# A change to a kernel

A Trainium2 kernel in Tile for eight cores. Each change is traced through the code before it is run; then its result is given, and at the end why.

## The inputs

From the reference program:

~~~python
kernel_name = 'mk_prb_d1_jaxref_r4_b65854'
~~~

The reference program's inputs, by name, type and shape, before any split over the cores:

~~~text
L0_attn_x: bfloat16 [2, 2048, 512]
L0_attn_in_proj_w: bfloat16 [2048, 512]
L0_attn_conv_w: bfloat16 [1024, 4]
L0_attn_conv_b: bfloat16 [1024]
L0_attn_x_proj_w: bfloat16 [1296, 1024]
L0_attn_dt_proj_w: bfloat16 [16, 16]
L0_attn_dt_proj_b: bfloat16 [16]
L0_attn_A_log: bfloat16 [16]
L0_attn_D: bfloat16 [16]
L0_attn_out_proj_w: bfloat16 [512, 1024]
L0_ffn_w1: bfloat16 [1408, 512]
L0_ffn_w2: bfloat16 [1408, 512]
L0_ffn_w3: bfloat16 [512, 1408]
~~~

## The kernel

This version passes the check below.

~~~python
import numpy as np
import ml_dtypes
from concourse import mybir
import concourse.bass as bass
BF = mybir.dt.bfloat16
F32 = mybir.dt.float32
AF = mybir.ActivationFunctionType
OP = mybir.AluOpType
PS = bass.MemoryType.PSUM
AX = mybir.AxisListType
def input_shard_spec():
    eight = (("core_a", "core_b", "hbm"), None)
    return {
        "L0_attn_in_proj_w": eight,
        "L0_ffn_w1": eight,
        "L0_ffn_w2": eight,
        "L0_ffn_w3": eight,
        "L0_attn_out_proj_w": eight,
    }
def _consts():
    bf = ml_dtypes.bfloat16
    k = np.arange(128)
    tri = (k[:, None] <= k[None, :]).astype(np.float32)
    cbf = np.concatenate([np.eye(128, dtype=np.float32), tri], axis=1).astype(bf)
    col = np.arange(2048) // 128
    r = np.arange(64)
    ind = np.where(((r % 32)[:, None] == col[None, :]) & (r % 32 < 16)[:, None], -1.0, 0.0).astype(bf)
    lsel = np.zeros((8, 512), np.float32)
    for e in range(2):
        for c in range(4):
            lsel[e * 4 + c, c * 128:(c + 1) * 128] = 1.0
    pc = np.zeros((8, 8), np.float32)
    for rank in range(8):
        q = rank % 4
        pc[rank, 0] = 1.0 if q > 0 else 0.0
        for j in range(3):
            pc[rank, 1 + j] = 0.0 if j < q else -30000.0
        pc[rank, 4] = 1.0 if q > 1 else 0.0
        pc[rank, 5] = 1.0 if q > 2 else 0.0
    return tri, cbf, ind, lsel.astype(bf), pc
def kernel(tc, ins, outs):
    nc = tc.nc
    out = outs[0].rearrange("b s d -> (b s) d")
    x = ins["L0_attn_x"].rearrange("b s d -> (b s) d")
    win, wxp = ins["L0_attn_in_proj_w"], ins["L0_attn_x_proj_w"]
    tri_d, cbf_d, ind_d, lsel_d, pc_d = (nc.inline_tensor(a, name=n) for a, n in zip(
        _consts(), ("k_tri", "k_cbf", "k_ind", "k_lsel", "k_pc")))
    stg = nc.dram_tensor("stg", [8, 128, 1056], BF)
    cst_d = nc.dram_tensor("cst_d", [2, 16, 512], BF)
    V, A, G, T, S = nc.vector, nc.scalar, nc.gpsimd, nc.tensor, nc.sync
    def heads(ap, n=8):
        return ap.rearrange("p (h q) -> p h q", h=n)
    def over(ap, n=8):
        return ap.unsqueeze(2).to_broadcast([128, n, 64])
    with (
        tc.tile_pool(name="P", bufs=1) as P,
        tc.tile_pool(name="W", bufs=2) as W,
        tc.tile_pool(name="mm", bufs=5, space=PS) as MM,
        tc.tile_pool(name="sm", bufs=3, space=PS) as SM,
    ):
        e_win = [P.tile([128, 8, 512], BF, name=f"e_win{i}", tag=f"t_win{i}") for i in range(2)]
        e_wx = P.tile([128, 8, 1024], BF, name="e_wx", tag="t_wx")
        e_wbc = P.tile([128, 8, 256], BF, name="e_wbc", tag="t_m3")
        e_w12 = P.tile([128, 8, 1408], BF, name="e_w12")
        e_w3o = P.tile([128, 8, 1216], BF, name="e_w3o")
        e_gam = P.tile([128, 8, 4], F32, name="e_gam")
        outg = nc.dram_tensor("outg", [4, 8, 128, 512], BF)
        shared = [e_win[0][:], e_win[1][:], e_wx[:], e_wbc[:], e_w12[:], e_w3o[:], e_gam[:], stg[:], outg[:]]
        with (
            tc.collective(replica_groups=[list(range(8))], shared_outs=shared, sems=12) as cc,
            tc.manual_schedule(engines={mybir.EngineType.PE, mybir.EngineType.Activation, mybir.EngineType.DVE,
                                        mybir.EngineType.Pool}),
        ):
            sems = list(cc.sems)
            def bcast(dst, src, acq=None, pat="R p f -> S p R f"):
                s = sems.pop(0)
                inc = cc.remote_dma_broadcast_einops(dst, src, remote_sem=s, repeat=pat)
                cc.wait_inc(s, inc, acquire=[dst if acq is None else acq])
            A.preload_act_table_set("natural_log_exp_and_others")
            pid = S.partition_id()
            natw = P.tile([128, 2, 512], BF, name="natw", tag="t_xd0")
            cbf = P.tile([128, 256], BF, name="cbf")
            ident, trib = cbf[:, 0:128], cbf[:, 128:256]
            A.dma_start(out=cbf[:], in_=cbf_d[:, :])
            A.dma_start(out=natw[:], in_=win.rearrange("(i p) d -> p i d", p=128))
            nat12 = P.tile([88, 4, 512], BF, name="nat12", tag="t_m0")
            nat3 = P.tile([64, 1408], BF, name="nat3")
            nato = P.tile([64, 1024], BF, name="nato")
            xt = P.tile([128, 5, 512], BF, name="xt")
            V.memset(xt[:, 4, :], 0.0)
            xr = x[bass.ds(pid * 512, 512), :].rearrange("(t p) d -> p t d", p=128)
            S.dma_start(out=xt[:, 0:2, :], in_=xr[:, 0:2])
            S.dma_start(out=xt[:, 2:4, :], in_=xr[:, 2:4])
            S.dma_start(out=xt[0:3, 4, :], in_=x[bass.ds((pid * 512 + 4093) % 4096, 3), :])
            pcb = P.tile([128, 8], F32, name="pcb")
            S.dma_start(out=pcb[:], in_=pc_d[bass.ds(pid, 1), :].to_broadcast([128, 8]))
            cwb = P.tile([128, 8, 4], BF, name="cwb")
            cbb = P.tile([128, 8], BF, name="cbb")
            S.dma_start(out=nat12[:, 0:2, :], in_=ins["L0_ffn_w1"].rearrange("(b p) d -> p b d", p=88))
            S.dma_start(out=nat12[:, 2:4, :], in_=ins["L0_ffn_w2"].rearrange("(b p) d -> p b d", p=88))
            with nc.allow_non_contiguous_dma(reason="small weights"):
                S.dma_start(out=cwb[:], in_=ins["L0_attn_conv_w"].rearrange("(m p) k -> p m k", p=128))
                S.dma_start(out=cbb[:], in_=ins["L0_attn_conv_b"][:].rearrange("(m p) -> p m", p=128))
            S.dma_start(out=nat3[:], in_=ins["L0_ffn_w3"][:, :])
            natx = P.tile([128, 1024], BF, name="natx", tag="t_f0")
            natbc = P.tile([32, 1024], BF, name="natbc", tag="t_f2")
            S.dma_start(out=natbc[:], in_=wxp[bass.ds(pid * 32 + 1040, 32), :])
            S.dma_start(out=natx[:], in_=wxp[bass.ds(pid * 128, 128), :])
            wdt = P.tile([16, 1024], BF, name="wdt")
            dtwT = P.tile([16, 16], BF, name="dtwT")
            rows = P.tile([128, 48], BF, name="rows")
            with nc.allow_non_contiguous_dma(reason="small weights"):
                S.dma_start(out=wdt[:], in_=wxp[1024:1040, :])
                S.dma_start(out=dtwT[:], in_=ins["L0_attn_dt_proj_w"].rearrange("h r -> r h"))
            for i, nm in enumerate(("L0_attn_dt_proj_b", "L0_attn_A_log", "L0_attn_D")):
                S.dma_start(out=rows[:, i * 16:(i + 1) * 16], in_=ins[nm][:].partition_broadcast(128))
            S.dma_start(out=nato[:], in_=ins["L0_attn_out_proj_w"][:, :])
            tri = P.tile([128, 128], F32, name="tri")
            S.dma_start(out=tri[:], in_=tri_d[:, :])
            ones = P.tile([128, 128], F32, name="ones")
            V.memset(ones[:], 1.0)
            rx = P.tile([72, 2048], BF, name="rx")
            S.dma_start(out=rx[0:64, :], in_=ind_d[:, :])
            lx = P.tile([72, 512], BF, name="lx")
            V.memset(lx[:], 0.0)
            S.dma_start(out=lx[64:72, :], in_=lsel_d[:, :])
            gs = P.tile([128, 4], F32, name="gs")
            V.memset(gs[:], 0.0)
            junk = P.tile([88, 1408], BF, name="junk", tag="t_xd2")
            for i in range(2):
                pt = SM.tile([128, 512], BF, name="pt", tag="s")
                for kt in range(4):
                    T.transpose(pt[:, kt * 128:(kt + 1) * 128], natw[:, i, kt * 128:(kt + 1) * 128], ident)
                mw = P.tile([128, 512], BF, name=f"mw{i}")
                A.copy(mw[:], pt[:])
                bcast(e_win[i][:], mw[:])
            st = P.tile([128, 5, 6], F32, name="st")
            mv = P.tile([128, 5, 2], F32, name="mv")
            rstd = P.tile([128, 5], F32, name="rstd")
            xn = P.tile([128, 5, 512], BF, name="xn", tag="t_m2")
            xT = P.tile([128, 4, 512], BF, name="xT")
            xTh = P.tile([128, 4, 4], BF, name="xTh")
            def ln(lo, hi):
                for t in range(lo, hi):
                    V.bn_stats(out=st[:, t, :], in_=xt[:, t, :])
                for t in range(lo, hi):
                    V.bn_aggr(out=mv[:, t, :], in_=st[:, t, :])
                V.tensor_scalar(rstd[:, lo:hi], mv[:, lo:hi, 1], 1e-5, None, OP.add)
                A.activation(rstd[:, lo:hi], rstd[:, lo:hi], AF.Ln)
                A.activation(rstd[:, lo:hi], rstd[:, lo:hi], AF.Exp, scale=-0.5)
            def xnorm(t):
                V.tensor_scalar(xn[:, t, :], xt[:, t, :], mv[:, t, 0:1], rstd[:, t:t + 1], OP.subtract, OP.mult)
            def xtrans(hf):
                pt = SM.tile([128, 4, 256], BF, name="pt", tag="s")
                for t in range(2):
                    for kt in range(4):
                        T.transpose(pt[:, kt, t * 128:(t + 1) * 128],
                                    xn[:, hf * 2 + t, kt * 128:(kt + 1) * 128], ident)
                return pt
            def gpart(i):
                if i < 2:
                    A.activation(junk[:, 0:1024].rearrange("p (a b) -> p a b", a=2), nat12[:, 2 * i:2 * i + 2, :],
                                 AF.Abs, accum_out=gs[0:88, i:i + 1])
                else:
                    A.activation(junk[0:64, :], nat3[:], AF.Abs, accum_out=gs[0:64, 2:3])
            ln(0, 4)
            xnorm(0)
            xnorm(1)
            p0 = xtrans(0)
            xnorm(2)
            xnorm(3)
            V.tensor_copy(xT[:, :, 0:256], p0[:])
            p1 = xtrans(1)
            A.copy(xT[:, :, 256:512], p1[:])
            V.bn_stats(out=st[:, 4, :], in_=xt[:, 4, :])
            V.bn_aggr(out=mv[:, 4, :], in_=st[:, 4, :])
            V.tensor_scalar(rstd[:, 4:5], mv[:, 4:5, 1], 1e-5, None, OP.add)
            A.activation(rstd[:, 4:5], rstd[:, 4:5], AF.Ln)
            A.activation(rstd[:, 4:5], rstd[:, 4:5], AF.Exp, scale=-0.5)
            gpart(0)
            gpart(1)
            V.tensor_scalar(rstd[:, 4:5], rstd[:, 4:5], pcb[:, 0:1], None, OP.mult)
            xnorm(4)
            pt = SM.tile([128, 4, 4], BF, name="pt", tag="s")
            for kt in range(4):
                T.transpose(pt[:, kt, :], xn[0:4, 4, kt * 128:(kt + 1) * 128], ident[0:4, 0:4])
            V.tensor_copy(xTh[:], pt[:])
            cw = P.tile([128, 8, 4], F32, name="cw")
            cb = P.tile([128, 8], F32, name="cb")
            rowf = P.tile([128, 48], F32, name="rowf")
            V.tensor_copy(cw[:], cwb[:])
            V.tensor_copy(cb[:], cbb[:])
            def wi(z, m, kt):
                return e_win[m % 2][:, z * 4 + m // 2, kt * 128:(kt + 1) * 128]
            xb = P.tile([128, 8, 520], BF, name="xb", tag="t_m1")
            xbr = P.tile([128, 8, 512], BF, name="xbr", tag="t_xbr")
            sz = P.tile([128, 8, 512], BF, name="sz")
            dtW = P.tile([128, 8, 16], BF, name="dtW")
            mwx = P.tile([128, 8, 128], BF, name="mwx", tag="t_f1")
            mwbc = P.tile([128, 32, 8], BF, name="mwbc")
            conv = []
            def halo(par):
                ph = SM.tile([128, 4, 4], F32, name="ph", tag="s")
                for i in range(4):
                    for kt in range(4):
                        T.matmul(ph[:, i, :], lhsT=wi(0, 2 * i + par, kt), rhs=xTh[:, kt, :], start=kt == 0, stop=kt == 3)
                V.tensor_copy(xb[:, par:8:2, 1:4], ph[:, :, 0:3])
            def in_x(m):
                pm = MM.tile([128, 512], F32, name="pm", tag="m")
                for kt in range(4):
                    T.matmul(pm[:], lhsT=wi(0, m, kt), rhs=xT[:, kt, :], start=kt == 0, stop=kt == 3)
                A.copy(xb[:, m, 4:516], pm[:])
                t3 = W.tile([128, 512], BF, name="t3", tag="b1k", bufs=8)
                A.activation(t3[:], pm[:], AF.Identity, scale=cw[:, m, 3:4], bias=cb[:, m:m + 1])
                tk = []
                for k in range(3):
                    t_ = W.tile([128, 512], BF, name=f"t{k}", tag="b1k", bufs=8)
                    V.tensor_scalar(t_[:], xb[:, m, 1 + k:513 + k], cw[:, m, k:k + 1], None, OP.mult)
                    tk.append(t_)
                V.tensor_tensor(tk[0][:], tk[0][:], tk[1][:], OP.add)
                V.tensor_tensor(tk[2][:], tk[2][:], t3[:], OP.add)
                V.tensor_tensor(tk[0][:], tk[0][:], tk[2][:], OP.add)
                conv.append((m, tk[0]))
            def silu_x():
                m, t_ = conv.pop(0)
                A.activation(xbr[:, m, :], t_[:], AF.Silu)
            def in_z(m):
                pm = MM.tile([128, 512], F32, name="pm", tag="m")
                for kt in range(4):
                    T.matmul(pm[:], lhsT=wi(1, m, kt), rhs=xT[:, kt, :], start=kt == 0, stop=kt == 3)
                A.activation(sz[:, m, :], pm[:], AF.Silu)
            halo(0)
            A.preload_act_table_set("silu_and_others")
            in_x(0)
            in_x(2)
            gpart(2)
            bcast(e_gam[:], gs[:])
            silu_x()
            in_x(4)
            silu_x()
            in_x(6)
            silu_x()
            pt = SM.tile([128, 8, 32], BF, name="pt", tag="s")
            for kt in range(8):
                T.transpose(pt[:, kt, :], natbc[:, kt * 128:(kt + 1) * 128], ident[0:32, 0:32])
            A.copy(mwbc[:].rearrange("p i k -> p k i"), pt[:])
            bcast(e_wbc[:], mwbc[:].rearrange("p a b -> p (a b)"))
            halo(1)
            in_x(1)
            silu_x()
            pt = SM.tile([128, 8, 128], BF, name="pt", tag="s")
            for kt in range(8):
                T.transpose(pt[:, kt, :], natx[:, kt * 128:(kt + 1) * 128], ident)
            A.copy(mwx[:], pt[:])
            bcast(e_wx[:], mwx[:].rearrange("p a b -> p (a b)"))
            in_x(3)
            silu_x()
            in_x(5)
            silu_x()
            in_x(7)
            silu_x()
            V.tensor_copy(rowf[:], rows[:])
            in_z(0)
            silu_x()
            in_z(2)
            pw = SM.tile([128, 8, 16], F32, name="pw", tag="s")
            for kt in range(8):
                T.matmul(pw[:, kt, :], lhsT=wdt[:, kt * 128:(kt + 1) * 128], rhs=dtwT[:], start=True, stop=True)
            V.tensor_copy(dtW[:], pw[:])
            gsum = P.tile([128, 4], F32, name="gsum")
            thr = P.tile([128, 4], F32, name="thr")
            nthr = P.tile([128, 4], F32, name="nthr")
            V.tensor_reduce(gsum[:], e_gam[:].rearrange("p r k -> p k r"), AX.X, OP.add)
            pg = SM.tile([128, 4], F32, name="pg", tag="s")
            T.matmul(pg[:], lhsT=ones[:], rhs=gsum[:], start=True, stop=True)
            V.tensor_scalar(thr[:], pg[:], 1.0 / 720896.0, 1e-8, OP.mult, OP.add)
            V.tensor_scalar(nthr[:], thr[:], -0.5, None, OP.mult)
            V.tensor_scalar(thr[:], thr[:], 0.5, None, OP.mult)
            in_z(4)
            in_z(6)
            in_z(1)
            in_z(3)
            qt = P.tile([88, 3456], BF, name="qt", tag="t_win1")
            q12 = qt[:, 0:2048].rearrange("p (a b) -> p a b", a=4)
            q3 = qt[0:64, 2048:3456]
            Drow = P.tile([128, 1024], BF, name="Drow")
            for i in range(2):
                q_, w_ = q12[:, 2 * i:2 * i + 2, :], nat12[:, 2 * i:2 * i + 2, :]
                V.tensor_scalar(q_, w_, thr[0:88, i:i + 1], None, OP.is_gt)
                V.scalar_tensor_tensor(q_, w_, nthr[0:88, i:i + 1], q_, OP.is_lt, OP.subtract)
            G.tensor_scalar(q3, nat3[:], thr[0:64, 2:3], None, OP.is_gt)
            G.tensor_copy(heads(Drow[:], 16), over(rowf[:, 32:48], 16))
            in_z(5)
            in_z(7)
            def quant12():
                mw12 = P.tile([128, 16, 4, 2, 11], BF, name="mw12", tag="t_m3")
                for hf in range(2):
                    pt = SM.tile([128, 2, 352], BF, name="pt", tag="s")
                    for k in range(2):
                        kt = hf * 2 + k
                        for a in range(4):
                            T.transpose(pt[:, k, a * 88:(a + 1) * 88], q12[:, a, kt * 128:(kt + 1) * 128],
                                        ident[0:88, 0:88])
                        V.tensor_scalar(mw12[:, :, kt].rearrange("p i w j -> p w i j"),
                                        pt[:, k, :].rearrange("p (w i j) -> p w i j", w=2, i=16), -1.0, None, OP.mult)
                bcast(e_w12[:], mw12[:].rearrange("p a b c d -> p (a b c d)"))
            def quant3():
                V.scalar_tensor_tensor(q3, nat3[:], nthr[0:64, 2:3], q3, OP.is_lt, OP.subtract)
                mw3o = P.tile([128, 19, 64], BF, name="mw3o", tag="t_m1")
                q3v = q3.rearrange("p (h j) -> p j h", j=11)
                pt = SM.tile([128, 8, 64], BF, name="pt", tag="s")
                for j in range(8):
                    T.transpose(pt[:, j, :], nato[:, j * 128:(j + 1) * 128], ident[0:64, 0:64])
                A.copy(mw3o[:, 11:19, :], pt[:])
                pt = SM.tile([128, 11, 64], BF, name="pt", tag="s")
                for j in range(11):
                    T.transpose(pt[:, j, :], q3v[:, j], ident[0:64, 0:64])
                V.tensor_scalar(mw3o[:, 0:11, :], pt[:], -0.5, None, OP.mult)
                bcast(e_w3o[:], mw3o[:].rearrange("p a b -> p (a b)"))
            wxv = e_wx[:].rearrange("p r (k c) -> p r k c", k=8)
            wbcv = e_wbc[:].rearrange("p r (i k) -> p (r i) k", k=8)
            kord = (0, 2, 4, 6, 1, 3, 5, 7)
            pd = SM.tile([128, 4, 16], F32, name="pd", tag="s")
            for t in range(4):
                for kt in kord:
                    T.matmul(pd[:, t, :], lhsT=xbr[:, kt, t * 128:(t + 1) * 128], rhs=dtW[:, kt, :],
                             start=kt == 0, stop=kt == 7)
            v = P.tile([128, 4, 16], F32, name="v")
            V.tensor_tensor(v[:], pd[:], rowf[:, 0:16].unsqueeze(1).to_broadcast([128, 4, 16]), OP.add)
            av = P.tile([128, 4, 16], F32, name="av")
            nA = P.tile([128, 16], F32, name="nA")
            A.preload_act_table_set("natural_log_exp_and_others")
            A.activation(nA[:], rowf[:, 16:32], AF.Exp)
            A.activation(av[:], v[:], AF.Abs)
            A.activation(av[:], av[:], AF.Exp, scale=-1.0)
            A.activation(av[:], av[:], AF.Ln, bias=1.0)
            dt = P.tile([128, 4, 16], F32, name="dt")
            V.scalar_tensor_tensor(dt[:], v[:], 0.0, av[:], OP.max, OP.add)
            a_ = P.tile([128, 4, 16], F32, name="a_")
            V.scalar_tensor_tensor(a_[:], dt[:], -1.0, nA[:].unsqueeze(1).to_broadcast([128, 4, 16]), OP.mult, OP.mult)
            bc = []
            for i in range(2):
                pm = MM.tile([128, 512], F32, name="pm", tag="m")
                for kt in kord:
                    T.matmul(pm[:], lhsT=wbcv[:, i * 128:(i + 1) * 128, kt], rhs=xbr[:, kt, :],
                             start=kt == 0, stop=kt == 7)
                t_ = P.tile([128, 512], BF, name=f"bc{i}")
                A.copy(t_[:], pm[:])
                bc.append(t_)
            BT, CT = bc
            Xdt, Xw, DX, F, M = [], [], [], [None], []
            def x_proj(t):
                xd = P.tile([128, 1024], BF, name=f"xd{t}", tag=f"t_xd{t}")
                xw = P.tile([128, 1024], BF, name=f"xw{t}", tag=f"t_xw{t}")
                dx = P.tile([128, 1024], BF, name=f"dx{t}")
                for g in range(2):
                    gs_ = slice(g * 512, (g + 1) * 512)
                    pm = MM.tile([128, 512], F32, name="pm", tag="m")
                    for kt in range(8):
                        T.matmul(pm[:], lhsT=xbr[:, kt, t * 128:(t + 1) * 128], rhs=wxv[:, 4 * g:4 * g + 4, kt, :],
                                 start=kt == 0, stop=kt == 7)
                    xp = W.tile([128, 512], BF, name="xp", tag="b1k", bufs=8)
                    A.copy(xp[:], pm[:])
                    hs = slice(t * 16 + 8 * g, t * 16 + 8 * g + 8)
                    V.tensor_tensor(heads(xw[:, gs_]), heads(pm[:]), over(wdt_[:, hs]), OP.mult)
                    V.tensor_tensor(heads(xd[:, gs_]), heads(pm[:]), over(dt[:, t, 8 * g:8 * g + 8]), OP.mult)
                    G.tensor_tensor(dx[:, gs_], xp[:], Drow[:, gs_], OP.mult)
                Xdt.append(xd)
                Xw.append(xw)
                DX.append(dx)
            def state(c):
                dst = msg[:, 0:1024] if c == 3 else P.tile([128, 1024], BF, name=f"F{c + 1}", tag=f"t_f{c}")[:]
                for g in range(2):
                    gs_ = slice(g * 512, (g + 1) * 512)
                    pm = MM.tile([128, 512], F32, name="pm", tag="m")
                    T.matmul(pm[:], lhsT=Btok[:, c, :], rhs=Xw[c][:, gs_], start=True, stop=True)
                    if c == 0:
                        A.copy(dst[:, gs_], pm[:])
                    else:
                        tmp = W.tile([128, 512], F32, name="ftmp", tag="f2k", bufs=6)
                        G.tensor_tensor(heads(tmp[:]), heads(F[c][:, gs_]), over(dch[:, c, 8 * g:8 * g + 8]), OP.mult)
                        V.tensor_tensor(dst[:, gs_], tmp[:], pm[:], OP.add)
                F.append(dst)
            def scores(i):
                c, g = divmod(i, 4)
                if g == 0:
                    M.append(P.tile([128, 2048], BF, name=f"M{c}", tag=f"t_m{(0, 2, 3, 1)[c]}"))
                gs_ = slice(g * 512, (g + 1) * 512)
                pm = MM.tile([128, 512], F32, name="pm", tag="m")
                T.matmul(pm[:], lhsT=lx[:, c * 128:(c + 1) * 128], rhs=rx[:, gs_], start=True, stop=True)
                r_ = W.tile([128, 512], F32, name="r_", tag="f2k", bufs=6)
                A.activation(r_[:], pm[:], AF.Relu, scale=-1.0)
                l_ = W.tile([128, 512], BF, name="l_", tag="b1k", bufs=8)
                A.activation(l_[:], r_[:], AF.Exp, scale=-1.0)
                V.tensor_tensor(heads(M[c][:, gs_], 4), heads(l_[:], 4),
                                Gm[:, c, :].unsqueeze(1).to_broadcast([128, 4, 128]), OP.mult)
            hid = P.tile([128, 11, 512], BF, name="hid", tag="t_wx")
            w12v = e_w12[:].rearrange("p r (i k w j) -> p (r i) k w j", k=4, w=2, j=11)
            def ffn(j):
                p1 = MM.tile([128, 512], F32, name="pm", tag="m")
                p2 = MM.tile([128, 512], F32, name="pm", tag="m")
                for w_, p_ in ((0, p1), (1, p2)):
                    for kt in range(4):
                        T.matmul(p_[:], lhsT=w12v[:, :, kt, w_, j], rhs=xT[:, kt, :], start=kt == 0, stop=kt == 3)
                th = W.tile([128, 512], BF, name="th", tag="b1k", bufs=8)
                A.activation(th[:], p1[:], AF.Tanh, scale=0.5)
                V.scalar_tensor_tensor(hid[:, j, :], th[:], 1.0, p2[:], OP.add, OP.mult)
            quant12()
            pcs = SM.tile([128, 2, 64], F32, name="pcs", tag="s")
            af = a_[:].rearrange("p c h -> p (c h)")
            T.matmul(pcs[:, 0, :], lhsT=tri[:], rhs=af, start=True, stop=True)
            T.matmul(pcs[:, 1, :], lhsT=ones[:], rhs=af, start=True, stop=True)
            pct = SM.tile([16, 512], F32, name="pct", tag="s")
            for c in range(4):
                T.matmul(pct[:, c * 128:(c + 1) * 128], lhsT=a_[:, c, :], rhs=tri[:], start=True, stop=True)
            cs = P.tile([128, 2, 64], F32, name="cs")
            V.tensor_copy(cs[:], pcs[:])
            V.tensor_copy(lx[0:16, :], pct[:])
            V.tensor_tensor(lx[32:48, :], pct[:], lx[0:16, :], OP.subtract)
            S.dma_start(out=cst_d[0], in_=lx[0:16, :])
            S.dma_start(out=cst_d[1], in_=lx[32:48, :])
            for e in range(2):
                S.dma_start(out=rx[64 + 4 * e:68 + 4 * e, :].rearrange("c (h l) -> c h l", h=16),
                            in_=cst_d[e].rearrange("h (c l) -> c h l", c=4))
            wdec = P.tile([128, 64], F32, name="wdec")
            V.tensor_tensor(wdec[:], cs[:, 1, :], cs[:, 0, :], OP.subtract)
            A.activation(wdec[:], wdec[:], AF.Exp)
            wdt_ = P.tile([128, 64], F32, name="wdt_")
            V.tensor_tensor(wdt_[:], wdec[:], dt[:].rearrange("p c h -> p (c h)"), OP.mult)
            dch = P.tile([128, 4, 16], F32, name="dch")
            A.activation(dch[:].rearrange("p c h -> p (c h)"), cs[:, 1, :], AF.Exp)
            ecs = P.tile([128, 64], F32, name="ecs")
            A.activation(ecs[:], cs[:, 0, :], AF.Exp)
            msg = P.tile([128, 1056], BF, name="msg")
            V.tensor_reduce(msg[:, 1024:1056].bitcast(F32), cs[:, 1, :].rearrange("p (c h) -> p h c", c=4), AX.X, OP.add)
            pch = P.tile([128, 4, 16], F32, name="pch")
            V.tensor_copy(pch[:, 1, :], cs[:, 1, 0:16])
            for c in range(2, 4):
                V.tensor_tensor(pch[:, c, :], pch[:, c - 1, :], cs[:, 1, (c - 1) * 16:c * 16], OP.add)
            A.activation(pch[:, 1:4, :], pch[:, 1:4, :], AF.Exp)
            Btok = P.tile([128, 4, 128], BF, name="Btok")
            pt = SM.tile([128, 4, 128], BF, name="pt", tag="s")
            for c in range(4):
                T.transpose(pt[:, c, :], BT[:, c * 128:(c + 1) * 128], ident)
            A.copy(Btok[:], pt[:])
            Gm = P.tile([128, 4, 128], BF, name="Gm")
            x_proj(0)
            pgm = SM.tile([128, 4, 128], F32, name="pgm", tag="s")
            for c in range(4):
                cs_ = slice(c * 128, (c + 1) * 128)
                T.matmul(pgm[:, c, :], lhsT=BT[:, cs_], rhs=CT[:, cs_], start=True, stop=True)
            V.tensor_tensor(Gm[:], pgm[:], trib.unsqueeze(1).to_broadcast([128, 4, 128]), OP.mult)
            quant3()
            x_proj(1)
            state(0)
            scores(0)
            scores(1)
            x_proj(2)
            state(1)
            for i in range(2, 5):
                scores(i)
            x_proj(3)
            state(2)
            for i in range(5, 7):
                scores(i)
            ffn(0)
            state(3)
            bcast(stg[:], msg[:], pat="R p f -> S R p f")
            for j in range(1, 6):
                ffn(j)
                scores(6 + j)
            sin = P.tile([128, 3, 1056], BF, name="sin")
            S.dma_start(out=sin[:], in_=stg[bass.ds((pid // 4) * 4, 3), :, :].rearrange("r p f -> p r f"))
            Tj = [sin[:, j, 1024:1056].bitcast(F32) for j in range(3)]
            ew = P.tile([128, 3, 16], F32, name="ew")
            V.tensor_scalar(ew[:, 0, :], Tj[1], pcb[:, 4:5], pcb[:, 1:2], OP.mult, OP.add)
            V.scalar_tensor_tensor(ew[:, 0, :], Tj[2], pcb[:, 5:6], ew[:, 0, :], OP.mult, OP.add)
            V.tensor_scalar(ew[:, 1, :], Tj[2], pcb[:, 5:6], pcb[:, 2:3], OP.mult, OP.add)
            V.tensor_scalar(ew[:, 2, :], Tj[2], 0.0, pcb[:, 3:4], OP.mult, OP.add)
            A.activation(ew[:], ew[:], AF.Exp)
            Sc = [P.tile([128, 1024], BF, name=f"S{c}", tag=f"t_xw{c}") for c in range(4)]
            def carry0(g):
                gs_ = slice(g * 512, (g + 1) * 512)
                tj = []
                for j in range(3):
                    t_ = W.tile([128, 512], F32, name="t0", tag="f2k", bufs=6)
                    (G if j == 1 else V).tensor_tensor(heads(t_[:]), heads(sin[:, j, gs_]),
                                                       over(ew[:, j, 8 * g:8 * g + 8]), OP.mult)
                    tj.append(t_)
                V.tensor_tensor(tj[0][:], tj[0][:], tj[2][:], OP.add)
                V.tensor_tensor(Sc[0][:, gs_], tj[0][:], tj[1][:], OP.add)
            def carry(c, g):
                gs_ = slice(g * 512, (g + 1) * 512)
                E = V if g == 0 else G
                t_ = W.tile([128, 512], F32, name="t0", tag="f2k", bufs=6)
                E.tensor_tensor(heads(t_[:]), heads(Sc[0][:, gs_]), over(pch[:, c, 8 * g:8 * g + 8]), OP.mult)
                E.tensor_tensor(Sc[c][:, gs_], t_[:], F[c][:, gs_], OP.add)
            Yg = P.tile([128, 8, 512], BF, name="Yg", tag="t_xbr")
            w3v = e_w3o[:].rearrange("p r (j i) -> p j r i", j=19)
            outv = out.rearrange("(r t p) d -> t r p d", t=4, p=128)
            YX = []
            YXall = P.tile([128, 4, 1024], BF, name="yx", tag="t_win0")
            def y_off(c):
                yx = YXall[:, c, :]
                for g in range(2):
                    gs_ = slice(g * 512, (g + 1) * 512)
                    po = MM.tile([128, 512], F32, name="pm", tag="m")
                    T.matmul(po[:], lhsT=CT[:, c * 128:(c + 1) * 128], rhs=Sc[c][:, gs_], start=True, stop=True)
                    yt = W.tile([128, 512], BF, name="yt", tag="b1k", bufs=8)
                    V.tensor_tensor(heads(yt[:]), heads(po[:]), over(ecs[:, c * 16 + 8 * g:c * 16 + 8 * g + 8]), OP.mult)
                    G.tensor_tensor(yx[:, gs_], yt[:], DX[c][:, gs_], OP.add)
                YX.append(yx)
            def y_all(c):
                cs_ = slice(c * 128, (c + 1) * 128)
                for hf in range(2):
                    py = MM.tile([128, 4, 128], F32, name="py", tag="m")
                    for jj in range(4):
                        j = 4 * hf + jj
                        T.matmul(py[:, jj, :], lhsT=YX[c][:, j * 128:(j + 1) * 128], rhs=ident, start=True, stop=False,
                                 skip_group_check=True)
                        for h2 in range(2):
                            h = 2 * j + h2
                            T.matmul(py[64 * h2:64 * h2 + 64, jj, :], lhsT=Xdt[c][:, h * 64:(h + 1) * 64],
                                     rhs=M[c][:, h * 128:(h + 1) * 128], start=False, stop=True, skip_group_check=True)
                    V.tensor_tensor(Yg[:, 4 * hf:4 * hf + 4, cs_], py[:], sz[:, 4 * hf:4 * hf + 4, cs_], OP.mult)
            PO = []
            def ffn_down(t):
                po = MM.tile([128, 512], F32, name="pm", tag="m")
                for j in range(11):
                    T.matmul(po[:], lhsT=hid[:, j, t * 128:(t + 1) * 128], rhs=w3v[:, j], start=j == 0, stop=False)
                PO.append(po)
            def o_proj(t):
                po = PO[t]
                for j in range(8):
                    T.matmul(po[:], lhsT=Yg[:, j, t * 128:(t + 1) * 128], rhs=w3v[:, 11 + j], start=False, stop=j == 7)
                o_ = W.tile([128, 512], BF, name="o_", tag="b1k", bufs=8)
                V.tensor_tensor(o_[:], po[:], xt[:, t, :], OP.add)
                bcast(outg[t], o_[:], pat="R p f -> S R p f")
                S.dma_start(out=outv[t], in_=outg[t])
            carry0(0)
            carry0(1)
            ffn(6)
            scores(12)
            for c in range(1, 4):
                carry(c, 0)
                carry(c, 1)
                ffn(6 + c)
                scores(12 + c)
            y_off(0)
            ffn(10)
            y_off(1)
            ffn_down(0)
            y_all(0)
            ffn_down(1)
            y_off(2)
            y_all(1)
            o_proj(0)
            ffn_down(2)
            y_off(3)
            y_all(2)
            o_proj(1)
            ffn_down(3)
            y_all(3)
            o_proj(2)
            o_proj(3)
~~~

## The check

Each version is built for the chip and then run in the instruction-level simulator with its race detector on. The run must end, and the outputs must be finite and agree with the reference within bounds. A version can fail by a data race, a semaphore race, a deadlock, NaN or inf, wrong values, a read of memory that it has not written, or a refusal by the build. The simulator fills memory that was never written with NaN and refuses most reads of bytes that still belong to an earlier tile. Tile gives a tile its slot at its first write; tiles of one tag take their slots in the order in which the code first writes them, while other ready work may be reordered; a deadlock over slots is found when the kernel is built. The race detector takes semaphore waits and drains, with what follows from them, as order. Queue order serves between TensorE's matmuls and transposes, except in the row-tile case below; on another engine it does not order a compute instruction's write after an earlier compute instruction's read, whatever the distance. It also counts as data races, when nothing orders them, two engines on one PSUM bank and 32-partition quadrant, reads included; two matmuls from different row tiles of one tiling mode into one bank and quadrant; and two Pool instructions in which different Q7 cores both read or both write the same 16 partitions, the cores being counted from each operand's start partition. A wait on an engine's compute instruction covers its earlier compute instructions. Most reads of SBUF or PSUM bytes last written under another tensor's name are refused, padding included.

## Change 1, to the kernel above

~~~diff
--- before.py
+++ after.py
@@ -89,41 +89,42 @@
             xt = P.tile([128, 5, 512], BF, name="xt")
             V.memset(xt[:, 4, :], 0.0)
             xr = x[bass.ds(pid * 512, 512), :].rearrange("(t p) d -> p t d", p=128)
-            S.dma_start(out=xt[:, 0:2, :], in_=xr[:, 0:2])
-            S.dma_start(out=xt[:, 2:4, :], in_=xr[:, 2:4])
-            S.dma_start(out=xt[0:3, 4, :], in_=x[bass.ds((pid * 512 + 4093) % 4096, 3), :])
             pcb = P.tile([128, 8], F32, name="pcb")
-            S.dma_start(out=pcb[:], in_=pc_d[bass.ds(pid, 1), :].to_broadcast([128, 8]))
-            cwb = P.tile([128, 8, 4], BF, name="cwb")
-            cbb = P.tile([128, 8], BF, name="cbb")
-            S.dma_start(out=nat12[:, 0:2, :], in_=ins["L0_ffn_w1"].rearrange("(b p) d -> p b d", p=88))
-            S.dma_start(out=nat12[:, 2:4, :], in_=ins["L0_ffn_w2"].rearrange("(b p) d -> p b d", p=88))
-            with nc.allow_non_contiguous_dma(reason="small weights"):
-                S.dma_start(out=cwb[:], in_=ins["L0_attn_conv_w"].rearrange("(m p) k -> p m k", p=128))
-                S.dma_start(out=cbb[:], in_=ins["L0_attn_conv_b"][:].rearrange("(m p) -> p m", p=128))
-            S.dma_start(out=nat3[:], in_=ins["L0_ffn_w3"][:, :])
+            cwr = P.tile([8, 5, 128], BF, name="cwr")
             natx = P.tile([128, 1024], BF, name="natx", tag="t_f0")
             natbc = P.tile([32, 1024], BF, name="natbc", tag="t_f2")
-            S.dma_start(out=natbc[:], in_=wxp[bass.ds(pid * 32 + 1040, 32), :])
-            S.dma_start(out=natx[:], in_=wxp[bass.ds(pid * 128, 128), :])
             wdt = P.tile([16, 1024], BF, name="wdt")
             dtwT = P.tile([16, 16], BF, name="dtwT")
             rows = P.tile([128, 48], BF, name="rows")
-            with nc.allow_non_contiguous_dma(reason="small weights"):
-                S.dma_start(out=wdt[:], in_=wxp[1024:1040, :])
-                S.dma_start(out=dtwT[:], in_=ins["L0_attn_dt_proj_w"].rearrange("h r -> r h"))
-            for i, nm in enumerate(("L0_attn_dt_proj_b", "L0_attn_A_log", "L0_attn_D")):
-                S.dma_start(out=rows[:, i * 16:(i + 1) * 16], in_=ins[nm][:].partition_broadcast(128))
-            S.dma_start(out=nato[:], in_=ins["L0_attn_out_proj_w"][:, :])
+            S.dma_start(out=xt[0:3, 4, :], in_=x[bass.ds((pid * 512 + 4093) % 4096, 3), :])
+            S.dma_start(out=xt[:, 0:2, :], in_=xr[:, 0:2])
+            S.dma_start(out=xt[:, 2:4, :], in_=xr[:, 2:4])
+            S.dma_start(out=cwr[:, 0:4, :].rearrange("m a b -> m (a b)"),
+                        in_=ins["L0_attn_conv_w"].rearrange("(m p) k -> m (p k)", p=128))
+            S.dma_start(out=cwr[:, 4, :], in_=ins["L0_attn_conv_b"][:].rearrange("(m p) -> m p", p=128))
+            S.dma_start(out=pcb[:], in_=pc_d[bass.ds(pid, 1), :].to_broadcast([128, 8]))
+            A.dma_start(out=nat12[:, 0:2, :], in_=ins["L0_ffn_w1"].rearrange("(b p) d -> p b d", p=88))
+            A.dma_start(out=nat12[:, 2:4, :], in_=ins["L0_ffn_w2"].rearrange("(b p) d -> p b d", p=88))
+            def late_loads(gate):
+                A.copy(nat3[0:1, 0:1], gate)
+                S.dma_start(out=nat3[:], in_=ins["L0_ffn_w3"][:, :])
+                S.dma_start(out=natbc[:], in_=wxp[bass.ds(pid * 32 + 1040, 32), :])
+                S.dma_start(out=natx[:], in_=wxp[bass.ds(pid * 128, 128), :])
+                with nc.allow_non_contiguous_dma(reason="small weights"):
+                    S.dma_start(out=wdt[:], in_=wxp[1024:1040, :])
+                    S.dma_start(out=dtwT[:], in_=ins["L0_attn_dt_proj_w"].rearrange("h r -> r h"))
+                for i, nm in enumerate(("L0_attn_dt_proj_b", "L0_attn_A_log", "L0_attn_D")):
+                    S.dma_start(out=rows[:, i * 16:(i + 1) * 16], in_=ins[nm][:].partition_broadcast(128))
+                S.dma_start(out=nato[:], in_=ins["L0_attn_out_proj_w"][:, :])
+                S.dma_start(out=tri[:], in_=tri_d[:, :])
+                S.dma_start(out=rx[0:64, :], in_=ind_d[:, :])
+                S.dma_start(out=lx[64:72, :], in_=lsel_d[:, :])
             tri = P.tile([128, 128], F32, name="tri")
-            S.dma_start(out=tri[:], in_=tri_d[:, :])
             ones = P.tile([128, 128], F32, name="ones")
             V.memset(ones[:], 1.0)
             rx = P.tile([72, 2048], BF, name="rx")
-            S.dma_start(out=rx[0:64, :], in_=ind_d[:, :])
             lx = P.tile([72, 512], BF, name="lx")
             V.memset(lx[:], 0.0)
-            S.dma_start(out=lx[64:72, :], in_=lsel_d[:, :])
             gs = P.tile([128, 4], F32, name="gs")
             V.memset(gs[:], 0.0)
             junk = P.tile([88, 1408], BF, name="junk", tag="t_xd2")
@@ -133,21 +134,21 @@
                     T.transpose(pt[:, kt * 128:(kt + 1) * 128], natw[:, i, kt * 128:(kt + 1) * 128], ident)
                 mw = P.tile([128, 512], BF, name=f"mw{i}")
                 A.copy(mw[:], pt[:])
+                if i == 0:
+                    late_loads(mw[0:1, 0:1])
                 bcast(e_win[i][:], mw[:])
+            pcw = SM.tile([128, 5, 8], BF, name="pcw", tag="s")
+            for k in range(5):
+                src = cwr[:, 0:4, :].rearrange("m a b -> m (a b)").rearrange("m (p k) -> m k p", k=4)[:, k] if k < 4 \
+                    else cwr[:, 4, :]
+                T.transpose(pcw[:, k, :], src, ident[0:8, 0:8])
+            cw = P.tile([128, 5, 8], F32, name="cw")
             st = P.tile([128, 5, 6], F32, name="st")
             mv = P.tile([128, 5, 2], F32, name="mv")
             rstd = P.tile([128, 5], F32, name="rstd")
             xn = P.tile([128, 5, 512], BF, name="xn", tag="t_m2")
             xT = P.tile([128, 4, 512], BF, name="xT")
             xTh = P.tile([128, 4, 4], BF, name="xTh")
-            def ln(lo, hi):
-                for t in range(lo, hi):
-                    V.bn_stats(out=st[:, t, :], in_=xt[:, t, :])
-                for t in range(lo, hi):
-                    V.bn_aggr(out=mv[:, t, :], in_=st[:, t, :])
-                V.tensor_scalar(rstd[:, lo:hi], mv[:, lo:hi, 1], 1e-5, None, OP.add)
-                A.activation(rstd[:, lo:hi], rstd[:, lo:hi], AF.Ln)
-                A.activation(rstd[:, lo:hi], rstd[:, lo:hi], AF.Exp, scale=-0.5)
             def xnorm(t):
                 V.tensor_scalar(xn[:, t, :], xt[:, t, :], mv[:, t, 0:1], rstd[:, t:t + 1], OP.subtract, OP.mult)
             def xtrans(hf):
@@ -163,7 +164,18 @@
                                  AF.Abs, accum_out=gs[0:88, i:i + 1])
                 else:
                     A.activation(junk[0:64, :], nat3[:], AF.Abs, accum_out=gs[0:64, 2:3])
-            ln(0, 4)
+            V.bn_stats(out=st[:, 4, :], in_=xt[:, 4, :])
+            for t in range(4):
+                V.bn_stats(out=st[:, t, :], in_=xt[:, t, :])
+            for t in range(5):
+                V.bn_aggr(out=mv[:, t, :], in_=st[:, t, :])
+            V.tensor_scalar(rstd[:], mv[:, :, 1], 1e-5, None, OP.add)
+            gpart(0)
+            A.activation(rstd[:], rstd[:], AF.Ln)
+            A.activation(rstd[:], rstd[:], AF.Exp, scale=-0.5)
+            gpart(1)
+            A.preload_act_table_set("silu_and_others")
+            V.tensor_copy(cw[:], pcw[:])
             xnorm(0)
             xnorm(1)
             p0 = xtrans(0)
@@ -171,25 +183,14 @@
             xnorm(3)
             V.tensor_copy(xT[:, :, 0:256], p0[:])
             p1 = xtrans(1)
-            A.copy(xT[:, :, 256:512], p1[:])
-            V.bn_stats(out=st[:, 4, :], in_=xt[:, 4, :])
-            V.bn_aggr(out=mv[:, 4, :], in_=st[:, 4, :])
-            V.tensor_scalar(rstd[:, 4:5], mv[:, 4:5, 1], 1e-5, None, OP.add)
-            A.activation(rstd[:, 4:5], rstd[:, 4:5], AF.Ln)
-            A.activation(rstd[:, 4:5], rstd[:, 4:5], AF.Exp, scale=-0.5)
-            gpart(0)
-            gpart(1)
+            V.tensor_copy(xT[:, :, 256:512], p1[:])
             V.tensor_scalar(rstd[:, 4:5], rstd[:, 4:5], pcb[:, 0:1], None, OP.mult)
             xnorm(4)
             pt = SM.tile([128, 4, 4], BF, name="pt", tag="s")
             for kt in range(4):
                 T.transpose(pt[:, kt, :], xn[0:4, 4, kt * 128:(kt + 1) * 128], ident[0:4, 0:4])
             V.tensor_copy(xTh[:], pt[:])
-            cw = P.tile([128, 8, 4], F32, name="cw")
-            cb = P.tile([128, 8], F32, name="cb")
             rowf = P.tile([128, 48], F32, name="rowf")
-            V.tensor_copy(cw[:], cwb[:])
-            V.tensor_copy(cb[:], cbb[:])
             def wi(z, m, kt):
                 return e_win[m % 2][:, z * 4 + m // 2, kt * 128:(kt + 1) * 128]
             xb = P.tile([128, 8, 520], BF, name="xb", tag="t_m1")
@@ -211,11 +212,11 @@
                     T.matmul(pm[:], lhsT=wi(0, m, kt), rhs=xT[:, kt, :], start=kt == 0, stop=kt == 3)
                 A.copy(xb[:, m, 4:516], pm[:])
                 t3 = W.tile([128, 512], BF, name="t3", tag="b1k", bufs=8)
-                A.activation(t3[:], pm[:], AF.Identity, scale=cw[:, m, 3:4], bias=cb[:, m:m + 1])
+                G.tensor_scalar(t3[:], xb[:, m, 4:516], cw[:, 3, m:m + 1], cw[:, 4, m:m + 1], OP.mult, OP.add)
                 tk = []
                 for k in range(3):
                     t_ = W.tile([128, 512], BF, name=f"t{k}", tag="b1k", bufs=8)
-                    V.tensor_scalar(t_[:], xb[:, m, 1 + k:513 + k], cw[:, m, k:k + 1], None, OP.mult)
+                    V.tensor_scalar(t_[:], xb[:, m, 1 + k:513 + k], cw[:, k, m:m + 1], None, OP.mult)
                     tk.append(t_)
                 V.tensor_tensor(tk[0][:], tk[0][:], tk[1][:], OP.add)
                 V.tensor_tensor(tk[2][:], tk[2][:], t3[:], OP.add)
@@ -229,12 +230,9 @@
                 for kt in range(4):
                     T.matmul(pm[:], lhsT=wi(1, m, kt), rhs=xT[:, kt, :], start=kt == 0, stop=kt == 3)
                 A.activation(sz[:, m, :], pm[:], AF.Silu)
+            in_x(0)
             halo(0)
-            A.preload_act_table_set("silu_and_others")
-            in_x(0)
             in_x(2)
-            gpart(2)
-            bcast(e_gam[:], gs[:])
             silu_x()
             in_x(4)
             silu_x()
@@ -259,40 +257,45 @@
             silu_x()
             in_x(7)
             silu_x()
-            V.tensor_copy(rowf[:], rows[:])
             in_z(0)
-            silu_x()
+            gpart(2)
+            bcast(e_gam[:], gs[:])
             in_z(2)
+            silu_x()
+            in_z(4)
+            in_z(6)
+            in_z(1)
             pw = SM.tile([128, 8, 16], F32, name="pw", tag="s")
             for kt in range(8):
                 T.matmul(pw[:, kt, :], lhsT=wdt[:, kt * 128:(kt + 1) * 128], rhs=dtwT[:], start=True, stop=True)
             V.tensor_copy(dtW[:], pw[:])
+            V.tensor_copy(rowf[:], rows[:])
+            in_z(3)
+            in_z(5)
+            in_z(7)
             gsum = P.tile([128, 4], F32, name="gsum")
             thr = P.tile([128, 4], F32, name="thr")
             nthr = P.tile([128, 4], F32, name="nthr")
-            V.tensor_reduce(gsum[:], e_gam[:].rearrange("p r k -> p k r"), AX.X, OP.add)
-            pg = SM.tile([128, 4], F32, name="pg", tag="s")
-            T.matmul(pg[:], lhsT=ones[:], rhs=gsum[:], start=True, stop=True)
-            V.tensor_scalar(thr[:], pg[:], 1.0 / 720896.0, 1e-8, OP.mult, OP.add)
-            V.tensor_scalar(nthr[:], thr[:], -0.5, None, OP.mult)
-            V.tensor_scalar(thr[:], thr[:], 0.5, None, OP.mult)
-            in_z(4)
-            in_z(6)
-            in_z(1)
-            in_z(3)
             qt = P.tile([88, 3456], BF, name="qt", tag="t_win1")
             q12 = qt[:, 0:2048].rearrange("p (a b) -> p a b", a=4)
             q3 = qt[0:64, 2048:3456]
             Drow = P.tile([128, 1024], BF, name="Drow")
-            for i in range(2):
-                q_, w_ = q12[:, 2 * i:2 * i + 2, :], nat12[:, 2 * i:2 * i + 2, :]
-                V.tensor_scalar(q_, w_, thr[0:88, i:i + 1], None, OP.is_gt)
-                V.scalar_tensor_tensor(q_, w_, nthr[0:88, i:i + 1], q_, OP.is_lt, OP.subtract)
-            G.tensor_scalar(q3, nat3[:], thr[0:64, 2:3], None, OP.is_gt)
-            G.tensor_copy(heads(Drow[:], 16), over(rowf[:, 32:48], 16))
-            in_z(5)
-            in_z(7)
+            def quant():
+                V.tensor_reduce(gsum[:], e_gam[:].rearrange("p r k -> p k r"), AX.X, OP.add)
+                pg = SM.tile([128, 4], F32, name="pg", tag="s")
+                T.matmul(pg[:], lhsT=ones[:], rhs=gsum[:], start=True, stop=True)
+                V.tensor_scalar(thr[:], pg[:], 1.0 / 720896.0, 1e-8, OP.mult, OP.add)
+                V.tensor_scalar(nthr[:], thr[:], -0.5, None, OP.mult)
+                V.tensor_scalar(thr[:], thr[:], 0.5, None, OP.mult)
+                for i in range(2):
+                    G.tensor_scalar(q12[:, 2 * i:2 * i + 2, :], nat12[:, 2 * i:2 * i + 2, :], thr[0:88, i:i + 1], None,
+                                    OP.is_gt)
+                G.tensor_copy(heads(Drow[:], 16), over(rowf[:, 32:48], 16))
+                G.tensor_scalar(q3, nat3[:], thr[0:64, 2:3], None, OP.is_gt)
             def quant12():
+                for i in range(2):
+                    V.scalar_tensor_tensor(q12[:, 2 * i:2 * i + 2, :], nat12[:, 2 * i:2 * i + 2, :], nthr[0:88, i:i + 1],
+                                           q12[:, 2 * i:2 * i + 2, :], OP.is_lt, OP.subtract)
                 mw12 = P.tile([128, 16, 4, 2, 11], BF, name="mw12", tag="t_m3")
                 for hf in range(2):
                     pt = SM.tile([128, 2, 352], BF, name="pt", tag="s")
@@ -405,7 +408,7 @@
                 th = W.tile([128, 512], BF, name="th", tag="b1k", bufs=8)
                 A.activation(th[:], p1[:], AF.Tanh, scale=0.5)
                 V.scalar_tensor_tensor(hid[:, j, :], th[:], 1.0, p2[:], OP.add, OP.mult)
-            quant12()
+            quant()
             pcs = SM.tile([128, 2, 64], F32, name="pcs", tag="s")
             af = a_[:].rearrange("p c h -> p (c h)")
             T.matmul(pcs[:, 0, :], lhsT=tri[:], rhs=af, start=True, stop=True)
@@ -450,9 +453,10 @@
                 cs_ = slice(c * 128, (c + 1) * 128)
                 T.matmul(pgm[:, c, :], lhsT=BT[:, cs_], rhs=CT[:, cs_], start=True, stop=True)
             V.tensor_tensor(Gm[:], pgm[:], trib.unsqueeze(1).to_broadcast([128, 4, 128]), OP.mult)
-            quant3()
+            quant12()
             x_proj(1)
             state(0)
+            quant3()
             scores(0)
             scores(1)
             x_proj(2)
~~~

### Trace

1. Hunks in order.
 - Loads: `cwb`/`cbb` become `cwr` [8,5,128]; `nat12` loads move to the Activation queue; weight and constant loads move into `late_loads(gate)`, opened by an `A.copy` into `nat3[0:1, 0:1]`.
 - Loop over `natw`: calls `late_loads` at i == 0. After it, five transposes go into `pcw` (tag "s"), and `cw` becomes [128,5,8].
 - Layer norm: `ln` is removed; one pass covers all five columns of `rstd`; the silu preload moves up.
 - The second copy of `xT` goes to VectorE; `cb` is gone.
 - `in_x`: `t3` is made on GpSimd from `xb`, and `cw` is indexed `[:, k, m:m+1]`.
 - Calls: `in_x(0)` now stands before `halo(0)`; `gpart(2)`, the `e_gam` broadcast, `pw`, `rowf` and the last `silu_x` move.
 - `quant()` holds the thresholds and greater-than compares; `quant12` and `quant3` move later.

2. Does the delayed load overtake its gate? `A.copy(nat3[0:1, 0:1], gate)` writes `nat3`, and the load of `nat3` rewrites that byte pair, so Tile orders the load after the copy. The other late loads have no such overlap and may start earlier, which harms no value. `tri`, `rx` and `lx` are closure names bound before the call at i == 0. `V.memset(lx[:], 0.0)` precedes the load into `lx[64:72]`. Closed.

3. Is the new weight layout right? Row m of `cwr[:, 0:4]`, flattened, holds 512 values, element p*4+k being conv_w[m*128+p, k]. The view `m (p k) -> m k p` at k gives [8,128] with step 4. Its transpose with the 8x8 identity is [128,8], so `pcw[p,k,m]` is weight k of channel m*128+p. k = 0 lands at bytes 0 to 15 and k = 4 (the bias row) at 64 to 79; all runs are even and word aligned, where the Trainium skill on PSUM says a two-byte transpose puts each element at its own address. `cw[:, 3, m:m+1]` and `cw[:, 4, m:m+1]` are then tap 3 and the bias, both F32. Closed by these indices.

4. Do the PSUM slots of tag "s" block? First writes run pt, pt, `pcw`, then `p0`. `p0` reuses the first pt, which `A.copy(mw[:], pt[:])` has released. `p1` uses the second pt's slot. `pcw` is read by `V.tensor_copy(cw[:], pcw[:])`, issued before `xnorm(0)`. No cycle.

5. Is the merged norm sound? `xt[:, 4]` is memset and then loaded in rows 0 to 2. Five `bn_stats` and five `bn_aggr` write all of `mv`. A zero row has variance 0, so Ln sees 1e-5. The scaling by `pcb[:, 0:1]` touches only column 4, before `xnorm(4)`. Closed.

6. Is `t3` legal on GpSimd? Its operands `xb`, `cw` and `t3` are all in SBUF and start at partition 0, so core spans agree. It reads columns 4 to 515 of `xb[:, m]`, written just before by `A.copy(xb[:, m, 4:516], pm[:])`. Closed for `t3`.

7. Who writes the other columns that `in_x` reads? The taps are `V.tensor_scalar(t_[:], xb[:, m, 1 + k:513 + k], ...)`. For k = 0 this is columns 1 to 512; k = 1, 2 to 513; k = 2, 3 to 514. Columns 1, 2 and 3 come only from `V.tensor_copy(xb[:, par:8:2, 1:4], ph[:, :, 0:3])` inside `halo`. For m = 1, 3, 5 and 7, `halo(1)` precedes `in_x(1)`. For m = 2, 4 and 6, `halo(0)` precedes `in_x(2)`. For m = 0 the new order is `in_x(0)`, `halo(0)`, `in_x(2)`.

8. Can the scheduler repair that order for m = 0? Tile takes dependencies from the traced order: the tap read is issued first, and the halo copy is a later write that must wait for it. Both are VectorE instructions, an engine listed in `manual_schedule`, so code order also stands. `xb` is the first tile of tag `t_m1`, and nothing memsets it. At `in_x(0)`, `xb[:, 0, 1:4]` therefore holds bytes that no instruction has written, in all 128 partitions. The k = 0 tap reads three such columns, k = 1 two, k = 2 one. The simulator's fill there is NaN. The read is certain on every schedule.

9. What would follow: output columns 0 to 2 of the m = 0 convolution are NaN, pass through `silu_x` into `xbr[:, 0]`, and feed the contractions over kt in B and C and, for t = 0, in `pd` and `x_proj`. The unwritten read comes ahead of all of these.

10. Remaining places, briefly. `silu_x` is called eight times in all: seven up to `in_x(7)` and one after `in_z(2)`, before `pd`. Semaphores: two win, wbc, wx, gam, w12, w3o, stg and four outg make 12, matching `sems=12`. In `quant`, GpSimd's compares write `q12`, after `in_z(7)` has read the `t_win1` tenant, and VectorE reads them in `quant12`. `mw12` (t_m3) follows the B/C reads of `e_wbc` and precedes `M2`; `nat12` (t_m0) has its last read in `quant12`, before `scores(0)`; `mw3o` (t_m1) precedes `M3`. `rowf` is copied before `Drow` and `v`. No further fault appears here.

11. Weighing: the only fault found is step 7's, and it does not depend on timing. The first halo columns of `xb[:, 0]` are read before their sole writer is issued. The forecast is a failure by reading memory that was never written, with NaN as its visible form should the run continue.

Verdict before the run: it reads memory that it has not written, or goes out of bounds (chance of passing: 3 in 100).

### Result

The version read memory that it had not written, or went out of bounds.

~~~text
concourse.bass_interp.WorkerFailure: Worker process crashed during simulation: 1 (exit code 1), 2 (exit code 1), 3 (exit code 1), 4 (exit code 1), 5 (exit code 1), 6 (exit code 1), 7 (exit code 1), 8 (exit code 1)
Worker 1 raised RuntimeError: Attempt to read data for sbuf tensor xb_248 (id: 42) accessed memory that's partially uninitialized
(The other workers' errors are in this exception's `raised`, and on stderr.)
~~~

## Trying a fix

Step 7 of the trace found this fault. The message names `xb_248` as partially uninitialized: at `in_x(0)`, columns 1 to 3 of `xb[:, 0]` are unwritten, since `halo(0)` is called afterwards. The repair must put `halo(0)` ahead of `in_x(0)` again.

~~~diff
--- before.py
+++ after.py
@@ -231,6 +231,6 @@
                     T.matmul(pm[:], lhsT=wi(1, m, kt), rhs=xT[:, kt, :], start=kt == 0, stop=kt == 3)
                 A.activation(sz[:, m, :], pm[:], AF.Silu)
+            halo(0)
             in_x(0)
-            halo(0)
             in_x(2)
             silu_x()
~~~

With `halo(0)` first, columns 1 to 3 of every even m are written before any tap reads them; `halo(1)` already precedes `in_x(1)`. No tile, slot or semaphore count changes. The risk is a second fault hidden behind the first: the late loads, the `cw` layout, the GpSimd `t3`, or the slots of tag "s" and tag "b1k" in the rearranged calls. The trace found nothing there, so passing is the likelier end. Chance of passing: 83 in 100.

The patched version passed the check.

The run confirms the cause and shows no second fault; the patched version was not run on a chip. The patch cures the fault. It gives up one part of the change: on TensorE `halo(0)`, which needs `xTh`, again comes before the matmuls of `in_x(0)`. "must put `halo(0)` ahead of `in_x(0)`" is too strong: the halo copy is needed only before the taps, so a call inside `in_x`, after its `A.copy`, would serve.

## Why change 1 failed

The rule is the check's own: for most reads of SBUF or PSUM, every byte that an instruction reads must have been written by one earlier in the traced order, and Tile does not bring a later write forward. Before the change, the call of `halo(0)` ahead of `in_x(0)` protected these columns. By the code, a chip would take leftover bytes there in place of the three preceding tokens, giving wrong values or NaN (not run).

The trace in hindsight. Steps 7 and 8 decided it and hold: the column ranges, the only writer of columns 1 to 3 and the traced order agree with the message and with the run of the patched version. The twelve semaphores and eight `silu_x` calls of step 10 recount correctly. The patched version keeps everything else of the change, so its pass settles, for the simulator and taken together, the doubts of steps 2 to 6 and 10: the gated loads, the `pcw` transposes, the GpSimd `t3` and the moved quantisation. Step 9's NaN path was not run, since the read was refused first.

To carry over. When calls that fill different columns of one buffer are reordered, list for each reader every column it touches and check that each column's writer is issued earlier in the code.
